# A change to a kernel

A Trainium2 kernel in raw Bass. Each change is traced through the code before it is run; then its result is given, and at the end why.

## The inputs

From the reference program:

~~~python
kernel_name = 'mk_decoder_postln_d4_seqx_r8_a9c818'
~~~

The reference program's inputs, by name, type and shape:

~~~text
x: float32 [16, 64, 128]
ctx_1024: float32 [16, 64, 128]
mask_BxSx1_ff1: float32 [16, 64, 1]
mask_BxS2_bk0: bool [16, 64]
mask_SxS2_bk1: bool [64, 64]
mask_Bx1xSxS2_ik1: int32 [16, 1, 64, 64]
L0_attn_Wq_w: float32 [128, 128]
L0_attn_Wq_b: float32 [128]
L0_attn_Wk_w: float32 [128, 128]
L0_attn_Wk_b: float32 [128]
L0_attn_Wv_w: float32 [128, 128]
L0_attn_Wv_b: float32 [128]
L0_attn_Wo_w: float32 [128, 128]
L0_attn_Wo_b: float32 [128]
L0_attn_Ww_w: float32 [16, 128]
L0_attn_Ww_b: float32 [16]
L0_attn_Wr_w: float32 [16, 128]
L0_attn_Wr_b: float32 [16]
L0_xattn_WQ: float32 [128, 128]
L0_xattn_bQ: float32 [128]
L0_xattn_WK: float32 [128, 128]
L0_xattn_bK: float32 [128]
L0_xattn_WV: float32 [128, 128]
L0_xattn_bV: float32 [128]
L0_xattn_WO: float32 [128, 128]
L0_xattn_bO: float32 [128]
L0_ffn_wqkv: float32 [2, 128, 1536]
L0_ffn_q_scale: float32 [2, 64]
L0_ffn_k_scale: float32 [2, 64]
L0_ffn_wo: float32 [2, 512, 128]
L0_ffn_ln_g: float32 [2, 128]
L0_ffn_ln_b: float32 [2, 128]
L0_ffn_w1: float32 [2, 128, 682]
L0_ffn_b1: float32 [2, 682]
L0_ffn_w2: float32 [2, 341, 128]
L0_ffn_b2: float32 [2, 128]
L1_attn_W_qkv: float32 [384, 128]
L1_xattn_Wq: float32 [128, 128]
L1_xattn_bq: float32 [128]
L1_xattn_Wk: float32 [128, 128]
L1_xattn_bk: float32 [128]
L1_xattn_Wv: float32 [128, 128]
L1_xattn_bv: float32 [128]
L1_xattn_Wo: float32 [128, 128]
L1_xattn_bo: float32 [128]
L1_ffn_scores: float32 [512, 8]
L1_ffn_expert_weights: float32 [512, 2]
L1_ffn_top_experts: int32 [512, 2]
L1_ffn_w1: float32 [128, 1024]
L1_ffn_w2: float32 [1024, 128]
L2_attn_W_in: float32 [128, 128]
L2_attn_b_in: float32 [128]
L2_attn_W_out: float32 [128, 128]
L2_attn_b_out: float32 [128]
L2_attn_decay: float32 []
L2_attn_mix: float32 []
L2_xattn_Wqkv: float32 [128, 384]
L2_xattn_bqkv: float32 [384]
L2_xattn_Wo: float32 [128, 128]
L2_xattn_bo: float32 [128]
L2_ffn_w_router: float32 [16, 128]
L2_ffn_gate_up_proj: float32 [16, 128, 512]
L2_ffn_down_proj: float32 [16, 256, 128]
L2_ffn_w_gate: float32 [256, 128]
L2_ffn_w_up: float32 [256, 128]
L2_ffn_w_down: float32 [128, 256]
L3_attn_W_q: float32 [128, 128]
L3_attn_W_k: float32 [128, 128]
L3_attn_W_v: float32 [128, 128]
L3_attn_W_o: float32 [128, 128]
L3_attn_b_o: float32 [128]
L3_attn_rel_emb: float32 [511, 8]
L3_xattn_Wq: float32 [128, 128]
L3_xattn_Wk: float32 [128, 128]
L3_xattn_Wv: float32 [128, 128]
L3_xattn_Wo: float32 [128, 128]
L3_ffn_Wg: float32 [8, 128]
L3_ffn_W1: float32 [8, 128, 512]
L3_ffn_b1: float32 [8, 512]
L3_ffn_W2: float32 [8, 512, 128]
L3_ffn_b2: float32 [8, 128]
~~~

## The kernel

This version passes the check below. Parts that the changes do not touch are left out, as marked.

~~~python
from contextlib import ExitStack
import numpy as np
import concourse.bass as bass
from concourse import mybir
ALU = mybir.AluOpType
ACT = mybir.ActivationFunctionType
F32 = mybir.dt.float32
I32 = mybir.dt.int32
U8 = mybir.dt.uint8
BF16 = mybir.dt.bfloat16
AX = mybir.AxisListType
P = 128
B, S = 16, 64
TOK = B * S
HALF = TOK // 2
NB = HALF // S
NT = HALF // P
MT = 2 * NT
# ... lines 19 to 23 left out
NE2, NF2 = 16, 256
NE3, NF3 = 8, 512
# ... lines 26 to 50 left out
class Tally:
    def __init__(self):
        self.count = {}
    def __call__(self, sem, n=1):
        self.count[id(sem)] = self.count.get(id(sem), 0) + n
        return self.count[id(sem)]
    def now(self, sem):
        return self.count.get(id(sem), 0)
# ... lines 59 to 157 left out
CHAIN_HALVES = ("dve.sc", "pool.ce", "act.ex", "pe.tu", "act.pt")
# ... lines 159 to 194 left out
def chain_jobs(stages):
    jobs, x_from = {}, -1
    for k, name in enumerate(stages):
# ... lines 198 to 204 left out
        for t in range(MT):
            for s_ in range(2 if name == "x2" else 1):
                for step, h, needs in chain_rows(name, t, s_):
# ... lines 208 to 210 left out
                    for n in needs:
                        own = h if step in CHAIN_HALVES else 1
# ... lines 213 to 218 left out
def chain_plan(stages):
# ... lines 220 to 248 left out
    for _ in jobs:
# ... lines 250 to 283 left out
        out[engine].append((what, name, (2 if name == "x2" else 1) * key[2] + key[3], key[2], key[3], key[4]))
    return out, max(end.values())
MIX0 = ["project", "scale", "state", "mix"]
STATE_BANK = ((4, 5), (3, 7))
BLOCKS = (TOK + NE2 * (P - 1)) // P
BATCHES = [(0, 4), (4, 16), (16, BLOCKS)]
# ... lines 290 to 296 stand in the diff
            gup, down, e3w1, e3w2, out):
    at, width = columns(FIRST + REST)
    eat, ewidth = columns(EARLY)
    n_first = sum(n for _, n in FIRST)
    RAWS, VS_WIDE, VS_NARROW = 3, 6, 4
    slots_x = nc.dram_tensor("slots_x", (BLOCKS * P, P + 1), F32, kind="Internal").ap()
# ... lines 303 to 309 stand in the diff
            return ctx.enter_context(nc.sbuf_tensor(name, shape, dt))
        def sem(name):
# ... lines 312 to 315 left out
        pairs = sb("pairs", [P, 4, HALF])
        X = sb("X", [P, MT, P])
        X1 = sb("X1", [P, MT, P])
        XB_id = sb("XB_id", [P, MT, P + 1])
# ... lines 320 to 331 left out
        ON = sb("ON", [P, 4, 2, P])
# ... lines 333 to 341 left out
        mixed = sb("mixed", [P, 3, P])
# ... lines 343 to 358 left out
        YF = sb("YF", [P, TOK])
# ... lines 360 to 365 left out
        zero = sb("zero", [P, P])
        ones = sb("ones", [P, P])
        tri = sb("tri", [P, P])
        newrow = sb("newrow", [P, NE2, MT])
        steps24 = sb("steps24", [P, BLOCKS + 1])
        full8 = sb("full8", [P, MT])
        slot = sb("slot", [P, MT], I32)
        owner = sb("owner", [P, BLOCKS + 1], I32)
        whose = sb("whose", [P, BLOCKS + 1])
        token_of = sb("token_of", [P, BLOCKS])
        upward = sb("upward", [P, 1])
        blk = sb("blk", [P, 3, NE3])
# ... lines 378 to 384 stand in the diff
        def w(name, a=0, b=None):
            o, n = at[name]
            return W[:, o + a:o + (n if b is None else b)]
# ... lines 388 to 399 left out
        lg, one, two, tmp, sig, gate = (
# ... lines 401 to 404 left out
        before = PM[:, :, :, :].rearrange("p a b q -> p (a b q)")[:, 0:(BLOCKS + 1) * NE2].rearrange("p (j e) -> p j e", e=NE2)
# ... lines 406 to 435 left out
        e2_w = room(0, NE2 * WIDE2, "p (e n) -> p e n", e=NE2)
        e3_w = room(0, NE3 * WIDE3, "p (e n) -> p e n", e=NE3)
        staged_w = [cap[:, 0].rearrange("p b k -> p (b k)"), cap[:, 1].rearrange("p b k -> p (b k)"),
# ... lines 439 to 444 stand in the diff
        H3 = [pairs[:, 1 + i, :] for i in range(3)]
        total_y = YF[:, :].rearrange("p (t n) -> p t n", t=MT)
        back_rows = [X1, HT[:, :, :].rearrange("p (t b) k -> p t (b k)", t=MT)]
        bank = [ctx.enter_context(nc.psum_tensor(f"bank{i}", [P, 512], F32)) for i in range(8)]
        first_in, rest_in, masks_in, f0_in, f1_in, g_in, e2_in, e3_in, wo_in = (sem(n) for n in (
            "first_in", "rest_in", "masks_in", "f0_in", "f1_in", "g_in", "e2_in", "e3_in", "wo_in"))
# ... lines 451 to 454 left out
        pool_init, init_dve, mixed_ready, mixed_full, quad_ready, masked = (sem(n) for n in (
# ... lines 456 to 488 left out
        score_ready, choice_ready, silu_ready, xe_ready, first_staged, xs_ready = (sem(n) for n in (
            "score_ready", "choice_ready", "silu_ready", "xe_ready", "first_staged", "xs_ready"))
# ... lines 491 to 496 stand in the diff
        h3_ready = sem("h3_ready")
        acc_ready, row_added = (sem(n) for n in ("acc_ready", "row_added"))
# ... lines 499 to 523 left out
        def bc(ap, shape, dim):
            return ap.unsqueeze(dim).to_broadcast(shape)
# ... lines 526 to 533 left out
        def _(sp):
# ... lines 535 to 543 left out
            sp.dma_start(X[:, :, :], xtok).then_inc(masks_in, 16)
            sp.dma_start(CT[:, :], ctxT).then_inc(masks_in, 16)
            sp.dma_start(ew2[:, :, :], exw[:, 0:NT, :]).then_inc(masks_in, 16)
            def output_weights(name):
                d, o = P // att[name]["heads"], at[f"{name}.o"][0]
                for c in range(2):
                    own = small[:, o:o + P].rearrange("(h c d) n -> c h d n", c=2, d=d)[c]
                    for b in range(2):
                        sp.dma_start(WO[b * S:(b + 1) * S, att[name]["i"] % 4, b, c, :], own).then_inc(wo_in, 16)
# ... lines 553 to 556 left out
            sp.wait_ge(ot_stored, 8)
            sp.dma_start(big[:, 0:a1], early[:, 0:a1]).then_inc(f0_in, 16)
            sp.dma_start(big[:, a1:a2], early[:, a1:a2]).then_inc(f1_in, 16)
# ... lines 560 to 569 stand in the diff
            for e in range(0, NE2, 4):
                sp.dma_start(e2_w[:, e:e + 4, 0:2 * NF2], gup[e:e + 4].rearrange("e p n -> p e n")).then_inc(e2_in, 16)
                for c in range(2):
# ... lines 573 to 584 left out
            for hh in range(2):
                sp.dma_start(X1[:, NT * hh:NT * hh + NT, :],
                             back_y[HALF * hh:HALF * (hh + 1), :].rearrange("(t p) n -> p t n", p=P)).then_inc(gathered, 16)
            for name in ATT[4:]:
                output_weights(name)
            for t in range(MT):
# ... lines 591 to 594 left out
                for b in (2 * t, 2 * t + 1):
# ... lines 596 to 598 left out
                    for c in range(2):
                        skew = bass.AP(tensor=scratch, offset=b * P * 512 + c * S * 512 + S - 1,
# ... lines 601 to 603 left out
            for e in range(0, NE3, 4):
                sp.dma_start(e3_w[:, e:e + 4, 0:NF3], e3w1[e:e + 4].rearrange("e p n -> p e n")).then_inc(e3_in, 16)
                for c in range(4):
# ... lines 607 to 621 stand in the diff
                if t % 2:
                    sp.wait_ge(restored, 2 * MT + t // 2 + 1)
                else:
                    sp.wait_ge(x_ready, LAST_NORM - MT + t // 2 + 1)
                sp.dma_start(out[:, t:t + 1, :], X[:, t:t + 1, :]).then_inc(out_sent, 16)
            sp.wait_ge(out_sent, 16 * MT)
        @block.tensor
        def _(pe):
# ... lines 630 to 637 left out
            ident = w("ident")
            pe.wait_ge(first_in, 32)
            for step, g in lagged(MIX0, 8):
# ... lines 641 to 644 left out
                if step == "state":
                    pe.wait_ge(vw_ready, due(vw_ready))
                    pe.transpose(fill(2, qT_ready)[:, 0:P], QK[:, j, 0:P], ident).then_inc(qT_full, 1)
                    pe.wait_ge(vj_ready, due(vj_ready))
                    for h in range(2):
                        r = slice(h * S, (h + 1) * S)
                        ps = fill(STATE_BANK[j][h], am_ready)
                        for d in (h, 1 - h):
                            own = slice(d * S, (d + 1) * S)
# ... lines 654 to 656 left out
                if step == "mix":
# ... lines 658 to 660 left out
                    for c in range(8):
                        for d in range(2):
                            own = slice(d * S, (d + 1) * S)
# ... lines 664 to 672 left out
            def x_to_features(src, t, b, used_by, said):
                pe.transpose(fill(b, used_by)[:, 0:P], src[:, t, :], ident).then_inc(said, 1)
            f1_at = {}
            def chain(part):
                at_ = {("x", t): f1_at[t] for t in f1_at if part == 1}
                for step, name, u, t, s_, h in planned[part]["pe"]:
# ... lines 679 to 691 left out
                    if step == "y" and not a:
# ... lines 693 to 708 left out
                        else:
                            pe.transpose(ps[:, 0:P], tile(YF, t), ident).then_inc(y_full, 1)
# ... lines 711 to 766 left out
                    if step == "fo":
                        pe.wait_ge(on_ready, at_["on", t])
                        pe.transpose(fill(BK["fo"], o_ready)[:, 0:P], OB[:, t % 4, :], ident).then_inc(folded, 1)
# ... lines 770 to 794 left out
            def early_logits(x_at):
                pe.wait_ge(xt_ready, x_at)
                ps = fill(0, lg_ready)
                for t in range(EARLY3):
                    last = mm(ps[:, t * NE3:(t + 1) * NE3], tile(XT, t), w("e3.r"), start=True, stop=True)
                last.then_inc(logit_full, 1)
            def early_ranks():
# ... lines 802 to 815 stand in the diff
                    pe.wait_ge(g_in, 16)
                    pe.wait_ge(xt_ready, x_at)
                mm(fill(BK[f"up{c % 2}"], chunk_ready)[:, :], early_w("g.w1", c * P, (c + 1) * P), half(XT, 0),
# ... lines 819 to 825 left out
            def first_ffn():
                for step, l, t, n in local["pe"]:
# ... lines 828 to 890 left out
                    if step == "hn":
                        pe.wait_ge(hn_ready, n + 1)
                        pe.transpose(fill(b_[0], h2_ready)[:, 0:P], res[:, t % 4, :], ident).then_inc(normed, 1)
# ... lines 894 to 908 left out
                    if step == "ag":
                        pe.wait_ge(yf_ready, n + 1)
                        pe.transpose(fill(b_[0], again_used)[:, 0:P], tile(YF, t), ident).then_inc(again_full, 1)
# ... lines 912 to 914 left out
                    if step == "fy":
                        pe.wait_ge(yf_ready, n + 1)
                        pe.transpose(fill(b_[0], y_used)[:, 0:P], tile(YF, t), ident).then_inc(y_full, 1)
# ... lines 918 to 929 left out
            def top1_ffn():
# ... lines 931 to 935 left out
                def take(j):
                    pe.wait_ge(xg_in[0 if j < BATCHES[0][1] else 1], 16 if j < BATCHES[0][1] else 16 * (len(BATCHES) - 1))
                    pe.transpose(fill(j % 2, xe_ready)[:, 0:P], XG[j], ident).then_inc(xe_full, 1)
# ... lines 939 to 952 left out
                pe.wait_ge(one_ready, 1)
# ... lines 954 to 957 left out
                mm(ps[:, 1, :, :], ones[:, :], chosen, start=True, stop=True).then_inc(rank_full, 1)
# ... lines 959 to 966 left out
            def top2_ffn():
                logits("e3.r", NE3, range(MT - 1, MT))
                pe.wait_ge(one_ready, 4)
                ps = fill(7, slot_ready)
                own = slice(2 * EARLY3, 2 * MT)
                incl = two[:, :, :].rearrange("p a b -> p (a b)").rearrange("p (e m) -> p e m", e=NE3)
                ranks = ps[:, 0:(MT - EARLY3) * NE2].rearrange("p (e m) -> p e m", e=NE3)
# ... lines 974 to 977 left out
                mm(fill(5, slot_ready)[:, 0:NE3], ones[:, :], incl[:, :, 2 * MT - 1], start=True, stop=True).then_inc(rank_full, 1)
                pe.wait_ge(one_ready, 5)
# ... lines 980 to 984 left out
                for hh in range(2):
# ... lines 986 to 989 left out
                    last.then_inc(b2_full, 1)
                def take(j):
                    group = [j >= a for a in XG_GROUPS[1:]].count(True)
                    pe.wait_ge(xg3_in[group][0], xg3_in[group][1] + 16 * (XG_GROUPS[group + 1] - XG_GROUPS[group]))
                    pe.transpose(fill(j % 2, xe_ready)[:, 0:P], XG3[j][:, 0:P], ident).then_inc(xe_full, 1)
# ... lines 995 to 1013 left out
            pe.wait_ge(init_dve, 1)
# ... lines 1015 to 1020 left out
        def _(act):
# ... lines 1022 to 1048 left out
            def chain(part):
                for step, name, u, t, s_, h in planned[part]["act"]:
# ... lines 1051 to 1090 left out
                    if step == "x":
# ... lines 1092 to 1096 left out
                        if name == "x3":
                            act.copy(XB[:, t, :], X[:, t, :]).then_inc(xs_ready, 1)
                            act.copy(XK[t // EARLY3][:, t % EARLY3, 0:P], X[:, t, :]).then_inc(xs_ready, 1)
                    if step == "ex" and name == "x3" and t == MT - 1 and h == 1:
                        act.wait_ge(logit_full, 2)
                        act.copy(lg[:, 0:EARLY3, 0:NE3], bank[0][:, 0:EARLY3 * NE3].rearrange("p (t e) -> p t e", t=EARLY3)).then_inc(lg_ready, 1)
# ... lines 1103 to 1187 left out
            def top1_ffn():
# ... lines 1189 to 1192 left out
                def fetch(j):
                    if j >= 4:
                        act.wait_ge(block_full, j - 3)
                    act.copy(first_w[j % 4], big[:, bass.ds(start[j], WIDE2)]).then_inc(first_staged, 1)
# ... lines 1197 to 1202 left out
                act.activation(sig[:, :, :], lg[:, :, :], ACT.Sigmoid).then_inc(score_ready, 1)
                act.wait_ge(one_ready, 2)
                for t in range(MT):
                    act.activation(XB[:, t, :], X[:, t, :], ACT.Copy, scale=col[:, 2, t:t + 1]).then_inc(xs_ready, 1)
                gates(0)
                act.wait_ge(slot_ready, 2)
# ... lines 1209 to 1218 left out
            def top2_ffn():
# ... lines 1220 to 1242 left out
                for hh in range(2):
# ... lines 1244 to 1247 left out
                    for t in (NT * hh + 1, NT * hh + 3):
                        act.wait_ge(rstd_ready, 13 * MT + hh + 1)
                        act.activation(X[:, t, :], total_y[:, t, :], ACT.Identity, bias=veps[:, t, :], scale=rstd[:, t, :]).then_inc(restored, 1)
# ... lines 1251 to 1259 left out
        def _(dve):
            due = Tally()
            def link(ins):
                ins.then_inc(dve_link, 1)
                dve.wait_ge(dve_link, due(dve_link))
            tt, ts, stt = dve.tensor_tensor, dve.tensor_scalar, dve.scalar_tensor_tensor
# ... lines 1266 to 1281 left out
                dve.tensor_copy(next_token[:, 1:P], w("ident", 0, P - 1))
                link(dve.memset(next_token[:, 0:1], 0.0))
                link(dve.memset(next_token[:, S:S + 1], 0.0))
            def fading():
# ... lines 1286 to 1288 left out
                ts(omix[:, :], w("mix"), -1.0, 1.0, ALU.mult, ALU.add).then_inc(init_dve, 1)
            def mask_x0():
# ... lines 1291 to 1295 left out
                ts(c0, c0, BIG, None, ALU.add).then_inc(masked, 1)
            def mask_x2():
# ... lines 1298 to 1300 left out
                ts(c1, c1, -1e9 / att["x2"]["scale"], None, ALU.add).then_inc(masked, 1)
            def mask_x3():
                link(ts(cap3, m_ik[:, :, :], 0.0, BIG, ALU.not_equal, ALU.mult))
                ts(cap3, cap3, -1e9 / att["x3"]["scale"], None, ALU.add).then_inc(masked, 1)
            def rank_tables():
                link(dve.memset(ones[:, :], 1.0))
                link(dve.tensor_tensor_scan(tri[:, :], ones[:, :], w("ident"), 0.0, ALU.mult, ALU.add))
                link(dve.tensor_tensor_scan(steps24[:, :], ones[:, 0:BLOCKS + 1], ones[:, 0:BLOCKS + 1], 0.0, ALU.mult, ALU.add))
                link(ts(full8[:, :], w("down8"), -float(P), float(P * MT), ALU.mult, ALU.add))
                link(dve.tensor_reduce(upward[:, :], tri[:, :], AX.X, ALU.add))
                link(ts(upward[:, :], upward[:, :], -1.0, float(P), ALU.mult, ALU.add))
                link(ts(token_of[:, :], steps24[:, 0:BLOCKS], float(P), upward[:, :], ALU.mult, ALU.add))
# ... lines 1313 to 1322 stand in the diff
                dve.wait_ge(mixed_full, 1)
                dve.tensor_copy(x2b[:, :], bank[2][:, 0:2]).then_inc(quad_ready, 1)
# ... lines 1325 to 1334 left out
            for step, g in lagged(MIX0, 8):
                j = g % 2
                if step == "project":
# ... lines 1338 to 1345 left out
                    ts(SS[:, j, :], SS[:, j, :], 1e-24, None, ALU.max).then_inc(ss0_ready, 1)
                if step == "scale":
# ... lines 1348 to 1357 left out
                    tt(VW[:, j, :].rearrange("p (h d) -> p h d", d=8),
                       Z[:, j, 256:384].rearrange("p (h d) -> p h d", d=8),
                       bc(SG[:, j, 0:16], [P, 16, 8], 2), ALU.mult).then_inc(vw_ready, 1)
                if step == "state":
                    if g >= 2:
                        dve.wait_ge(mix_full, g - 1)
                    for h in range(2):
                        dve.wait_ge(state_full, 2 * g + h + 1)
                        tt(AM[:, j, 4 * h:4 * h + 4, :], bank[STATE_BANK[j][h]][:, 0:4 * S].rearrange("p (s n) -> p s n", s=4),
                           bc(w("blocks", 0, S), [P, 4, S], 1), ALU.mult).then_inc(am_ready, 1)
                    if g in between:
                        between[g]()
            dve.wait_ge(init_dve, 1)
# ... lines 1371 to 1375 left out
            def finish(src, t, first=0):
                i = first + t % 4
                ts(X[:, t, :], src, mv[:, i, 0:1], rstd[:, i, :], ALU.subtract, ALU.mult).then_inc(x_ready, 1)
                norm_at[i] = due(x_ready)
            def own_norm_done(t, first=0):
                if first + t % 4 in norm_at:
                    dve.wait_ge(x_ready, norm_at[first + t % 4])
            def chain(part):
                used = {}
                xt_at = {}
                for step, name, u, t, s_, h in planned[part]["dve"]:
# ... lines 1387 to 1406 left out
                    if step == "sc":
# ... lines 1408 to 1411 left out
                        for b in (h,):
# ... lines 1413 to 1418 left out
                            if a["mask"] is None:
                                link(dve.tensor_reduce(top, sc, AX.X, ALU.max))
                                tt(dst, sc, bc(top, [P, 8, S], 2), ALU.subtract).then_inc(centered, 1)
# ... lines 1422 to 1435 left out
                            dve.tensor_reduce(top, dst, AX.X, ALU.max).then_inc(mx_ready, 1)
# ... lines 1437 to 1446 left out
                    if step == "re":
# ... lines 1448 to 1461 left out
                        elif name == "gelu":
                            dve.wait_ge(ew_ready, 1)
                            stt(out_, bank[BK["y"]][:, 0:P], ew[:, t:t + 1], X[:, t, :], ALU.mult, ALU.add).then_inc(y_used, 1)
# ... lines 1465 to 1481 left out
                        if step == "re" and t == MT - 1:
                            early_slots()
# ... lines 1484 to 1495 stand in the diff
                by_e = lambda v: v.rearrange("p (e t k) -> p e t k", e=NE3, k=2)
                dve.wait_ge(rank_full, 2)
                link(tt(by_e(place), by_e(bank[0][:, 0:n]), hot[:, early, :, :].rearrange("p t k e -> p e t k"), ALU.mult))
                link(dve.tensor_reduce(slotf[:, 0:2 * EARLY3], place.rearrange("p (e m) -> p m e", e=NE3), AX.X, ALU.add))
                dve.tensor_copy(slot3[:, 0:2 * EARLY3], slotf[:, 0:2 * EARLY3]).then_inc(slot_ready, 1)
            def first_ffn():
# ... lines 1502 to 1511 left out
                for step, l, t, n in local["dve"]:
# ... lines 1513 to 1517 left out
                    if step == "r1":
# ... lines 1519 to 1521 left out
                        ts(ss[:, t, :], ss[:, t, :], 1e-24, None, ALU.max).then_inc(ss_ready, 1)
# ... lines 1523 to 1532 left out
                    if step == "zq":
# ... lines 1534 to 1536 left out
                        tt(zr, zr, bc(rn[:, t, 0:8], [P, 8, S], 2), ALU.mult).then_inc(zr_ready, 1)
                    if step == "min":
# ... lines 1539 to 1541 left out
                        tt(sm[:, t % 2, :].rearrange("p (h k) -> p h k", h=8),
                           bank[LOCAL_BANK["sc"][0]][:, :].rearrange("p (h k) -> p h k", h=8),
                           bc(w("causal"), [P, 8, S], 1), ALU.min).then_inc(f_capped, 1)
# ... lines 1545 to 1586 left out
            def choose_first(dst, src, n, table, own=slice(0, MT), top=0):
                size = [P, own.stop - own.start, n]
                at, best, seen = tmp[:, own, 0:n], col[:, top, own], col[:, 1, own]
                link(dve.tensor_reduce(best, src, AX.X, ALU.max))
                link(tt(at, src, bc(best, size, 2), ALU.is_equal))
                link(tt(at, at, bc(table, size, 1), ALU.mult))
                link(dve.tensor_reduce(seen, at, AX.X, ALU.max))
                return tt(dst, at, bc(seen, size, 2), ALU.is_equal)
            def top1_ffn():
                dve.wait_ge(logit_full, 1)
                dve.tensor_copy(lg[:, :, :], bank[6][:, 0:MT * NE2].rearrange("p (t e) -> p t e", t=MT)).then_inc(lg_ready, 1)
                dve.wait_ge(lg_ready, 1)
                choose_first(one[:, :, :], lg[:, :, :], NE2, w("down16")).then_inc(one_ready, 1)
                dve.wait_ge(one_ready, 1)
                dve.wait_ge(score_ready, 1)
                link(tt(gate[:, :, :], one[:, :, :], sig[:, :, :], ALU.mult))
                dve.tensor_reduce(col[:, 2, :], gate[:, :, :], AX.X, ALU.add).then_inc(one_ready, 1)
                dve.wait_ge(rank_full, 1)
                upto, count = bank[7][:, 0:P], bank[7][:, P:2 * P]
                flat = lambda v: v.rearrange("p a b -> p (a b)")
# ... lines 1607 to 1619 left out
                ts(slot[:, :], col[:, 3, :], -1.0, None, ALU.add).then_inc(slot_ready, 1)
# ... lines 1621 to 1623 left out
                ts(owner[:, :], whose[:, :], float(NE2 - 1), float(WIDE2), ALU.min, ALU.mult).then_inc(slot_ready, 1)
# ... lines 1625 to 1638 left out
                def result(j):
                    dve.wait_ge(block_full, j + 1)
                    dve.tensor_copy(YB[j], bank[6 + j % 2][:, 0:P]).then_inc(block_ready, 1)
                for i in range(BLOCKS + 4):
                    for lag, work in ((4, result), (2, hidden), (0, copied)):
                        if 0 <= i - lag < BLOCKS:
                            work(i - lag)
# ... lines 1646 to 1654 stand in the diff
                link(choose_first(one8, l8, NE3, w("down8"), late, 2))
                link(stt(l8, one8, -BIG, l8, ALU.mult, ALU.add))
                link(choose_first(two8, l8, NE3, w("down8"), late))
                dve.wait_ge(one_ready, 3)
                flat = lambda v: v.rearrange("p a b -> p (a b)")
                dve.tensor_tensor_scan(flat(two[:, :, :]), flat(newrow[:, :, :]), flat(one[:, :, :]), 0.0, ALU.mult,
                                       ALU.add).then_inc(one_ready, 1)
                tt(col[:, 3, :], col[:, 0, :], col[:, 2, :], ALU.subtract).then_inc(lg_ready, 1)
                dve.wait_ge(rank_full, 3)
                n = (MT - EARLY3) * NE2
                place = flat(sig[:, :, :])[:, n:2 * n]
                by_e = lambda v: v.rearrange("p (e t k) -> p e t k", e=NE3, k=2)
                link(tt(by_e(place), by_e(bank[7][:, 0:n]), hot[:, late, :, :].rearrange("p t k e -> p e t k"), ALU.mult))
                link(dve.tensor_reduce(slotf[:, MT:2 * MT], place.rearrange("p (e m) -> p m e", e=NE3), AX.X, ALU.add))
# ... lines 1669 to 1674 stand in the diff
                link(dve.tensor_tensor_scan(until, ones[:, 0:NE3], need, 0.0, ALU.mult, ALU.add))
                over, start_of = (PM[:, :, :, :].rearrange("p a b q -> p (a b q)")[:, i * BLOCKS3 * NE3:(i + 1) * BLOCKS3 * NE3].rearrange(
                    "p (j e) -> p j e", e=NE3) for i in range(2))
                link(tt(over, bc(until, [P, BLOCKS3, NE3], 1), bc(steps24[:, 0:BLOCKS3], [P, BLOCKS3, NE3], 2), ALU.is_lt))
                link(tt(start_of, over, bc(until, [P, BLOCKS3, NE3], 1), ALU.mult))
                link(dve.tensor_reduce(whose[:, 0:BLOCKS3], over, AX.X, ALU.add))
                ts(owner[:, 0:BLOCKS3], whose[:, 0:BLOCKS3], float(NE3 - 1), float(WIDE3), ALU.min, ALU.mult)
# ... lines 1682 to 1688 stand in the diff
                link(ts(col[:, 5, :], col[:, 4, :], 1.0, None, ALU.add))
                link(dve.reciprocal(col[:, 5, :], col[:, 5, :]))
                link(tt(col[:, 6, :], col[:, 5, :], col[:, 4, :], ALU.mult))
                g8 = gate[:, :, 0:NE3]
# ... lines 1693 to 1727 stand in the diff
                    for t in range(NT * hh, NT * hh + NT):
                        last = stt(total_y[:, t, :], back_rows[k][:, t, :], col[:, 5 + k, t:t + 1], total_y[:, t, :], ALU.mult, ALU.add)
                    last.then_inc(row_added, 1)
# ... lines 1731 to 1733 left out
                for hh in range(2):
                    own = slice(NT * hh, NT * hh + NT)
# ... lines 1736 to 1741 left out
                    ts(rstd[:, own, :], mv[:, own, 1:2], EPS, None, ALU.add).then_inc(var_ready, 1)
                    dve.wait_ge(score_ready, 3 + hh)
                    stt(veps[:, own, :], mv[:, own, 0:1], -1.0, rstd[:, own, :], ALU.mult, ALU.mult).then_inc(rstd_ready, 1)
                    for t in range(NT * hh, NT * hh + NT, 2):
                        ts(X[:, t, :], total_y[:, t, :], mv[:, t, 0:1], rstd[:, t, :], ALU.subtract, ALU.mult).then_inc(x_ready, 1)
            chain(0)
            link(rotary(0))
            link(rotary(1))
            first_ffn()
            chain(1)
# ... lines 1752 to 1758 stand in the diff
        def _(pool):
            due = Tally()
            def link(ins):
                ins.then_inc(pool_link, 1)
                pool.wait_ge(pool_link, due(pool_link))
            tt, ts = pool.tensor_tensor, pool.tensor_scalar
# ... lines 1765 to 1770 left out
            pool.memset(ON[:, :, :, :], 0.0).then_inc(zeroed, 1)
# ... lines 1772 to 1787 left out
            def chain(part):
                normed = [name for name in CHAINS[part] if name != "g"]
                first = due.now(x_ready)
                for step, name, u, t, s_, h in planned[part]["pool"]:
                    if step == "xb":
                        k = normed.index(name)
                        if k:
                            pool.wait_ge(x_ready, first + (k - 1) * MT + t + 1)
                        if name == "top1":
                            pool.wait_ge(gathered, 16 * 2)
                        if name == "x0":
                            link(ts(XB[:, t, :], w("x0.bo"), m_tok[:, t:t + 1], None, ALU.mult))
                            tt(XB[:, t, :], X[:, t, :], XB[:, t, :], ALU.add).then_inc(xb_ready, 1)
                        else:
                            b = w("Abo") if name == "a0" else w("ema.bout") if name == "ema" else X1[:, t, :] if name == "top1" else w(
                                f"{name}.bo")
                            tt(XB[:, t, :], X[:, t, :], b, ALU.add).then_inc(xb_ready if name in ATT else xtail_ready, 1)
                    if step == "kv":
                        pool.wait_ge(k_copied, due(k_copied))
                        quad = quad16[:, :] if name != "x2" else quad32[:, 4 * s_:4 * s_ + 4]
                        tt(keys(u), bc(KS[:, u % 4, :], [P, 4, P], 1), bc(quad, [P, 4, P], 2), ALU.mult).then_inc(k_split, 1)
                    if step == "ce":
# ... lines 1810 to 1812 left out
                        tt(v, v, bc(mx[:, slot, :], [P, 8, S], 2), ALU.subtract).then_inc(pcentered, 1)
# ... lines 1814 to 1816 left out
                if part == 2:
                    pool.wait_ge(slot_ready, 3)
                    pool.wait_ge(e3_in, 16 * 12)
                    sent(0, 2 * EARLY3)
                due(x_ready, MT * len(normed))
            def sent(a, b):
                for m in range(a, b):
# ... lines 1824 to 1826 left out
                    pool.indirect_dma_start(slots3_x, bass.IndirectOffsetOnAxis(ap=slot3[:, m:m + 1], axis=0), row, None).then_inc(scattered, 16)
            def first_ffn():
                var_before = due.now(var_ready)
                due(var_ready, 3 * MT)
                for step, l, t, n in local["pool"]:
# ... lines 1832 to 1837 left out
                    if step == "zk":
# ... lines 1839 to 1841 left out
                        tt(zk, zk, bc(rn[:, t, 8:16], [P, 8, S], 2), ALU.mult).then_inc(zk_ready, 1)
                    if step == "ce":
                        pool.wait_ge(f_mx, n + 1)
                        v = sm[:, t % 2, :].rearrange("p (h k) -> p h k", h=8)
                        tt(v, v, bc(mx[:, t % 2, :], [P, 8, S], 2), ALU.subtract).then_inc(f_centered, 1)
                    if step == "pn":
                        pool.wait_ge(sum_ready, n + 1)
                        v = PR(t).rearrange("p (g k) -> p g k", g=8)
                        tt(v, v, bc(mx[:, 2 + t % 2, :], [P, 8, S], 2), ALU.mult).then_inc(pn_ready, 1)
# ... lines 1851 to 1859 left out
            tt(ew[:, :].unsqueeze(2), ew2[:, :, 0:1], ew2[:, :, 1:2], ALU.add).then_inc(ew_ready, 1)
            chain(1)
            pool.wait_ge(slot_ready, 1)
            pool.wait_ge(e2_in, 16 * 14)
            for t in range(MT):
# ... lines 1865 to 1870 stand in the diff
                pool.indirect_dma_start(back_y, bass.IndirectOffsetOnAxis(ap=token_of[:, j:j + 1].bitcast(I32), axis=0), YB[j],
                                        None).then_inc(y_stored, 16)
            chain(2)
            pool.wait_ge(slot_ready, 4)
            sent(2 * EARLY3, 2 * MT)
            for j in range(BLOCKS3):
# ... lines 1877 to 1879 left out
def tables():
# ... lines 1881 to 1894 left out
    two = lambda a: np.concatenate([a, a], 0)
# ... lines 1896 to 1919 left out
def kernel(**inputs):
# ... lines 1921 to 1944 left out
    for l in range(2):
        b1 = i["L0_ffn_b1"][l]
# ... lines 1947 to 1966 left out
    two = lambda v: cat([v, v], 0)
# ... lines 1968 to 1985 left out
    for n, a in arrays.items():
        arrays[n] = a = np.ascontiguousarray(a)
        args.append(nc.dram_tensor(n, a.shape, mybir.dt.from_np(a.dtype), kind="ExternalInput").ap())
# ... lines 1989 to 1992 left out
~~~

## The check

Each version is built for the chip and then run in the instruction-level simulator with its race detector on. The run must end, and the outputs must be finite and agree with the reference within bounds. A version can fail by a data race, a semaphore race, a deadlock, NaN or inf, wrong values, a read of memory that it has not written, or a refusal by the build. The simulator fills memory that was never written with NaN and refuses most reads of bytes that still belong to an earlier tile. The race detector takes semaphore waits and drains, with what follows from them, as order. Queue order serves between TensorE's matmuls and transposes, except in the row-tile case below; on another engine it does not order a compute instruction's write after an earlier compute instruction's read, whatever the distance. It also counts as data races, when nothing orders them, two engines on one PSUM bank and 32-partition quadrant, reads included; two matmuls from different row tiles of one tiling mode into one bank and quadrant; and two Pool instructions in which different Q7 cores both read or both write the same 16 partitions, the cores being counted from each operand's start partition. A wait on an engine's compute instruction covers its earlier compute instructions. Most reads of SBUF or PSUM bytes last written under another tensor's name are refused, padding included.

## Change 1, to the kernel above

~~~diff
--- before.py
+++ after.py
@@ -290,7 +290,9 @@
 WIDE2 = 3 * NF2
 BLOCKS3 = (2 * TOK + NE3 * (P - 1)) // P
 WIDE3 = 2 * NF3 + 4
-ROWS3 = NE3 * TOK + BLOCKS3 * P
+REGION3 = TOK + P
+ROWS3 = NE3 * REGION3 + BLOCKS3 * P
+SPARE3 = (BLOCKS3 + NE3) * P
 EARLY3 = MT // 2
 XG_GROUPS = [0, 1, 2, 3, 6, 10, BLOCKS3]
 def decoder(nc, small, early, xperm, xtok, ctxT, mrow, mcol, mtok, pad_rows, att_rows, ik_rows, exw,
@@ -303,7 +305,7 @@
     back_y = nc.dram_tensor("back_y", (TOK + BLOCKS * P, P), F32, kind="Internal").ap()
     slots3_flat = nc.dram_tensor("slots3_x", (ROWS3 * (P + 1),), F32, kind="Internal").ap()
     slots3_x = slots3_flat.rearrange("(r n) -> r n", n=P + 1)
-    back3_y = nc.dram_tensor("back3_y", (2 * TOK + ROWS3, P), F32, kind="Internal").ap()
+    back3_y = nc.dram_tensor("back3_y", (2 * TOK + SPARE3, P), F32, kind="Internal").ap()
     scratch = nc.dram_tensor("rel_scratch", (MB, P * 512), F32, kind="Internal")
     with ExitStack() as ctx:
         def sb(name, shape, dt=F32):
@@ -378,7 +380,8 @@
         slotf = sb("slotf", [P, 2 * MT])
         slot3 = sb("slot3", [P, 2 * MT], I32)
         b1s = sb("b1s", [P, 3, 4])
-        fill3 = sb("fill3", [P, ROWS3 // P])
+        padf = sb("padf", [P, NE3])
+        pad3 = sb("pad3", [P, NE3], I32)
         first3 = sb("first3", [P, BLOCKS3], I32)
         base3 = sb("base3", [P, NE3])
         trim = sb("trim", [P, P])
@@ -439,6 +442,8 @@
                     Q[:, :, :, :].rearrange("p a c q -> p (a c q)")[:, 0:2 * NF3]]
         XK = [VX32[:, :, :, :].rearrange("p a h d -> p (a h d)")[:, 0:EARLY3 * (P + 1)].rearrange("p (t n) -> p t n", t=EARLY3),
               HT[:, :, :].rearrange("p b k -> p (b k)")[:, 0:EARLY3 * (P + 1)].rearrange("p (t n) -> p t n", t=EARLY3)]
+        pads = [ON[:, :, :, :].rearrange("p t b n -> p (t b n)")[:, e * (P + 1):(e + 1) * (P + 1)] for e in range(NE3 - 1)] + [
+            mixed[:, :, :].rearrange("p j n -> p (j n)")[:, 0:P + 1]]
         hot = one[:, :, :].rearrange("p a b -> p (a b)").rearrange("p (e t k) -> p t k e", e=NE3, k=2)
         XG3 = [pr[:, :, :, :, :].rearrange("p z i b k -> p (z i b k)")[:, i * (P + 1):(i + 1) * (P + 1)] for i in range(15)] + [
             sm[:, :, :].rearrange("p z n -> p (z n)")[:, i * (P + 1):(i + 1) * (P + 1)] for i in range(BLOCKS3 - 15)]
@@ -491,6 +496,7 @@
         lg_ready, one_ready, slot_ready, mid_ready, block_ready = (sem(n) for n in (
             "lg_ready", "one_ready", "slot_ready", "mid_ready", "block_ready"))
         scattered, y_stored, gathered, token_in = (sem(n) for n in ("scattered", "y_stored", "gathered", "token_in"))
+        padded = gathered
         xg_in = [sem(f"xg_in{i}") for i in range(2)]
         xg3_in = [(xg_in[0], 16), (xg_in[1], 16 * (len(BATCHES) - 1)), (f0_in, 16), (f1_in, 16), (g_in, 16), (token_in, 16)]
         b2_full, h3_full, staged = (sem(n) for n in ("b2_full", "h3_full", "staged"))
@@ -560,10 +566,10 @@
             sp.dma_start(big[:, a2:ewidth], early[:, a2:ewidth]).then_inc(g_in, 16)
             sp.wait_ge(pool_init, 5)
             sp.dma_start(slots_x[:, 0:P].rearrange("(i p) n -> p i n", p=P), bc(zero[:, :], [P, BLOCKS, P], 1)).then_inc(e2_in, 16)
-            sp.dma_start(slots3_x[:, 0:P].rearrange("(i p) n -> p i n", p=P), bc(zero[:, :], [P, ROWS3 // P, P], 1)).then_inc(e3_in, 16)
+            sp.dma_start(slots3_x[NE3 * REGION3:, 0:P].rearrange("(i p) n -> p i n", p=P), bc(zero[:, :], [P, BLOCKS3, P], 1)).then_inc(e3_in, 16)
             sp.wait_ge(gelu_done, 1)
             sp.wait_ge(x_ready, 5 * MT + 1)
-            sp.dma_start(slots3_x[:, P:P + 1].rearrange("(i p) n -> p i n", p=P), fill3[:, :].unsqueeze(2),
+            sp.dma_start(slots3_x[NE3 * REGION3:, P:P + 1].rearrange("(i p) n -> p i n", p=P), token_of[:, 0:BLOCKS3].unsqueeze(2),
                          allow_slow_non_contiguous=True).then_inc(e3_in, 16)
             sp.dma_start(slots_x[:, P:P + 1].rearrange("(i p) n -> p i n", p=P), token_of[:, :].unsqueeze(2),
                          allow_slow_non_contiguous=True).then_inc(e2_in, 16)
@@ -607,15 +613,24 @@
                     sp.dma_start(e3_w[:, e:e + 4, NF3 + c * P:NF3 + (c + 1) * P], e3w2[e:e + 4, c * P:(c + 1) * P, :].rearrange(
                         "e p n -> p e n")).then_inc(e3_in, 16)
             sp.wait_ge(slot_ready, 5)
-            first = [sp.value_load(first3[0:1, j:j + 1], min_val=0, max_val=(ROWS3 - P) * (P + 1)) for j in range(BLOCKS3)]
+            last_row = (ROWS3 - P) * (P + 1)
+            def rows_at(start):
+                return slots3_flat[bass.ds(start, P * (P + 1))].rearrange("(p n) -> p n", n=P + 1)
+            for e in range(NE3):
+                sp.dma_start(rows_at(sp.value_load(pad3[0:1, e:e + 1], min_val=0, max_val=last_row)), pads[e]).then_inc(padded, 16)
+            sp.wait_ge(slot_ready, 6)
+            first = [sp.value_load(first3[0:1, j:j + 1], min_val=0, max_val=last_row) for j in range(4)]
             sp.wait_ge(scattered, 16 * MT * 3)
+            sp.wait_ge(padded, 16 * (2 + NE3))
             for j in range(BLOCKS3):
                 group = [j >= a for a in XG_GROUPS[1:]].count(True)
-                sp.dma_start(XG3[j], slots3_flat[bass.ds(first[j], P * (P + 1))].rearrange("(p n) -> p n", n=P + 1)).then_inc(xg3_in[group][0], 16)
+                sp.dma_start(XG3[j], rows_at(first[j])).then_inc(xg3_in[group][0], 16)
+                if j + 4 < BLOCKS3:
+                    first.append(sp.value_load(first3[0:1, j + 4:j + 5], min_val=0, max_val=last_row))
             sp.wait_ge(y_stored, 16 * (BLOCKS + BLOCKS3))
             for hh in range(2):
                 for k in range(2):
-                    a = k * (TOK + ROWS3) + HALF * hh
+                    a = k * (TOK + SPARE3) + HALF * hh
                     sp.dma_start(back_rows[k][:, NT * hh:NT * hh + NT, :],
                                  back3_y[a:a + HALF, :].rearrange("(t p) n -> p t n", p=P)).then_inc(rel_back[2 * hh + k], 16)
             for t in range(MT):
@@ -802,14 +817,11 @@
                 pe.wait_ge(one_ready, 3)
                 due(slot_ready)
                 ps = fill(0, slot_ready)
-                ranks = ps[:, 0:EARLY3 * NE2].rearrange("p (e t k) -> p e t k", e=NE3, k=2)
-                mm(ranks, tri[:, :], hot[:, 0:EARLY3, :, :].rearrange("p t k e -> p e t k"), start=True, stop=False)
-                ranks = ps[:, 0:EARLY3 * NE2].rearrange("p (e m) -> p m e", e=NE3)
-                for m in range(2 * EARLY3 - 1):
-                    n = 2 * EARLY3 - 1 - m
-                    own = hot[:, m // 2, m % 2, :]
-                    mm(ranks[:, m + 1:, :], ones[:, :], bc(own, [P, n, NE3], 1), start=False, stop=False)
-                mm(ps[:, 0:EARLY3 * NE2].rearrange("p (e m) -> p e m", e=NE3), ident, bc(base3[:, :], [P, NE3, 2 * EARLY3], 2),
+                incl = two[:, :, :].rearrange("p a b -> p (a b)").rearrange("p (e m) -> p e m", e=NE3)
+                ranks = ps[:, 0:EARLY3 * NE2].rearrange("p (e m) -> p e m", e=NE3)
+                mm(ranks, ident, bc(base3[:, :], [P, NE3, 2 * EARLY3], 2), start=True, stop=False)
+                mm(ranks, ones[:, :], incl[:, :, 0:2 * EARLY3], start=False, stop=False)
+                mm(ranks.rearrange("p e (t k) -> p e t k", k=2), trim[:, :], hot[:, 0:EARLY3, :, :].rearrange("p t k e -> p e t k"),
                    start=False, stop=True).then_inc(rank_full, 1)
             def gelu_up(c, x_at):
                 if c == 0:
@@ -1313,10 +1325,8 @@
                 ts(token_of[:, :].bitcast(I32), token_of[:, :], float(TOK - P), None, ALU.add)
                 ts(XB_id[:, :, P].bitcast(I32), full8[:, :], upward[:, :], None, ALU.add)
                 link(tt(trim[:, :], tri[:, :], ones[:, :], ALU.subtract))
-                link(ts(base3[:, :], w("down8"), -float(TOK), float(TOK * NE3 - 1), ALU.mult, ALU.add))
-                link(dve.tensor_tensor_scan(fill3[:, :], ones[:, 0:ROWS3 // P], ones[:, 0:ROWS3 // P], 0.0, ALU.mult, ALU.add))
-                link(ts(fill3[:, :], fill3[:, :], float(P), upward[:, :], ALU.mult, ALU.add))
-                ts(fill3[:, :].bitcast(I32), fill3[:, :], float(TOK - P), None, ALU.add)
+                link(ts(base3[:, :], w("down8"), -float(REGION3), float(REGION3 * NE3 - 1), ALU.mult, ALU.add))
+                link(ts(padf[:, :], w("down8"), -float(P), upward[:, :], ALU.mult, ALU.add))
                 link(dve.memset(newrow[:, :, :], 1.0))
                 link(dve.memset(newrow[:, :, 0:1], 0.0))
             def query_bias():
@@ -1484,12 +1494,17 @@
             early = slice(0, EARLY3)
             def early_first():
                 l8, one8 = lg[:, early, 0:NE3], hot[:, early, 0, :]
+                dve.memset(hot[:, EARLY3:MT, :, :], 0.0).then_inc(init_dve, 1)
                 dve.wait_ge(lg_ready, 2)
                 link(choose_first(one8, l8, NE3, w("down8"), early, 2))
                 stt(l8, one8, -BIG, l8, ALU.mult, ALU.add).then_inc(lg_ready, 1)
             def early_second():
                 dve.wait_ge(lg_ready, 3)
-                choose_first(hot[:, early, 1, :], lg[:, early, 0:NE3], NE3, w("down8"), early).then_inc(one_ready, 1)
+                flat = lambda v: v.rearrange("p a b -> p (a b)")
+                link(choose_first(hot[:, early, 1, :], lg[:, early, 0:NE3], NE3, w("down8"), early))
+                dve.wait_ge(init_dve, 3)
+                dve.tensor_tensor_scan(flat(two[:, :, :]), flat(newrow[:, :, :]), flat(one[:, :, :]), 0.0, ALU.mult,
+                                       ALU.add).then_inc(one_ready, 1)
             def early_slots():
                 n = EARLY3 * NE2
                 place = sig[:, :, :].rearrange("p a b -> p (a b)")[:, 0:n]
@@ -1646,9 +1661,8 @@
             def top2_ffn():
                 late = slice(EARLY3, MT)
                 l8, one8, two8 = lg[:, late, 0:NE3], hot[:, late, 0, :], hot[:, late, 1, :]
-                dve.memset(newrow[:, 1:NE2:2, 0:1], 1.0).then_inc(init_dve, 1)
-                ts(XK[1][:, :, P].bitcast(I32), XB_id[:, late, P].bitcast(I32), float(TOK + ROWS3), None, ALU.add).then_inc(init_dve, 1)
-                dve.wait_ge(init_dve, 3)
+                ts(XK[1][:, :, P].bitcast(I32), XB_id[:, late, P].bitcast(I32), float(TOK + SPARE3), None, ALU.add).then_inc(init_dve, 1)
+                dve.wait_ge(init_dve, 4)
                 dve.wait_ge(logit_full, 3)
                 dve.tensor_copy(l8, bank[6][:, EARLY3 * NE3:MT * NE3].rearrange("p (t e) -> p t e", t=MT - EARLY3)).then_inc(lg_ready, 1)
                 dve.wait_ge(lg_ready, 4)
@@ -1669,6 +1683,8 @@
                 dve.tensor_copy(slot3[:, MT:2 * MT], slotf[:, MT:2 * MT]).then_inc(slot_ready, 1)
                 dve.wait_ge(rank_full, 4)
                 count = bank[5][:, 0:NE3]
+                link(tt(padf[:, :], count, base3[:, :], ALU.add))
+                ts(pad3[:, :], padf[:, :], 1.0, float(P + 1), ALU.add, ALU.mult).then_inc(slot_ready, 1)
                 need, until, more = blk[:, 0, :], blk[:, 1, :], flat(sig[:, :, :])[:, 0:NE3 * MT].rearrange("p (e i) -> p e i", e=NE3)
                 link(tt(more, bc(count, [P, NE3, MT], 2), bc(full8[:, :], [P, NE3, MT], 1), ALU.is_gt))
                 link(dve.tensor_reduce(need, more, AX.X, ALU.add))
@@ -1682,7 +1698,7 @@
                 firstf = token_of[:, 0:BLOCKS3]
                 link(dve.tensor_reduce(firstf, start_of, AX.X, ALU.max))
                 link(tt(firstf, steps24[:, 0:BLOCKS3], firstf, ALU.subtract))
-                link(ts(whose[:, 0:BLOCKS3], whose[:, 0:BLOCKS3], float(TOK), -float(P), ALU.mult, ALU.add))
+                link(ts(whose[:, 0:BLOCKS3], whose[:, 0:BLOCKS3], float(REGION3), -float(P), ALU.mult, ALU.add))
                 link(stt(firstf, firstf, float(P), whose[:, 0:BLOCKS3], ALU.mult, ALU.add))
                 ts(first3[:, :], firstf, float(P + 1), None, ALU.mult).then_inc(slot_ready, 1)
                 dve.wait_ge(score_ready, 2)
@@ -1693,35 +1709,35 @@
                 link(tt(g8, hot[:, :, 0, :], bc(col[:, 5, :], [P, MT, NE3], 2), ALU.mult))
                 link(tt(two[:, :, 0:NE3], hot[:, :, 1, :], bc(col[:, 6, :], [P, MT, NE3], 2), ALU.mult))
                 tt(g8, g8, two[:, :, 0:NE3], ALU.add).then_inc(one_ready, 1)
-                dve.wait_ge(slot_ready, 5)
+                dve.wait_ge(slot_ready, 6)
                 start = []
                 def owner_of(j):
                     start.append(dve.value_load(owner[0:1, j:j + 1], min_val=0, max_val=(NE3 - 1) * WIDE3))
-                for j in range(5):
-                    owner_of(j)
-                for hh in range(2):
-                    dve.wait_ge(b2_full, hh + 1)
-                    tt(total_y[:, NT * hh:NT * hh + NT, :], bank[hh][:, :].rearrange("p (t n) -> p t n", t=NT),
-                       X[:, NT * hh:NT * hh + NT, :], ALU.add).then_inc(acc_ready, 1)
-                for j in range(5, 12):
-                    owner_of(j)
-                dve.wait_ge(e3_in, 16 * 12)
-                link(dve.tensor_copy(e3_w[:, :, 2 * NF3:WIDE3], w("e3.b1").rearrange("p (e c) -> p e c", e=NE3)))
                 def fetch(j):
                     if j >= 3:
                         dve.wait_ge(block_full, BLOCKS + j - 2)
                     dve.tensor_copy(b1s[:, j % 3, :], big[:, 2 * NF3:][:, bass.ds(start[j], 4)])
                     dve.tensor_copy(staged_w[j % 3], big[:, bass.ds(start[j], 2 * NF3)]).then_inc(staged, 1)
+                dve.wait_ge(e3_in, 16 * 12)
+                link(dve.tensor_copy(e3_w[:, :, 2 * NF3:WIDE3], w("e3.b1").rearrange("p (e c) -> p e c", e=NE3)))
+                for j in range(3):
+                    owner_of(j)
+                    fetch(j)
+                for hh in range(2):
+                    dve.wait_ge(b2_full, hh + 1)
+                    tt(total_y[:, NT * hh:NT * hh + NT, :], bank[hh][:, :].rearrange("p (t n) -> p t n", t=NT),
+                       X[:, NT * hh:NT * hh + NT, :], ALU.add).then_inc(acc_ready, 1)
+                for j in range(3, 12):
+                    owner_of(j)
                 def result(j):
                     dve.wait_ge(block_full, BLOCKS + j + 1)
                     dve.tensor_copy(YB[j], bank[4 + j % 2][:, 0:P]).then_inc(block_ready, 1)
-                for i in range(BLOCKS3 + 3):
+                for i in range(3, BLOCKS3 + 3):
                     if i < BLOCKS3:
                         fetch(i)
-                    if i + 12 < BLOCKS3:
-                        owner_of(i + 12)
-                    if i >= 3:
-                        result(i - 3)
+                    if i + 9 < BLOCKS3:
+                        owner_of(i + 9)
+                    result(i - 3)
                 dve.wait_ge(acc_ready, 2)
                 def add_rows(hh, k):
                     dve.wait_ge(rel_back[2 * hh + k], 32 * MB // 4 + 16)
@@ -1752,7 +1768,8 @@
             top1_ffn()
             link(rel_rows())
             mask_x3()
-            ts(XK[0][:, :, P].bitcast(I32), XB_id[:, 0:EARLY3, P].bitcast(I32), float(TOK + ROWS3), None, ALU.add)
+            dve.memset(newrow[:, 1:NE2:2, 0:1], 1.0).then_inc(init_dve, 1)
+            ts(XK[0][:, :, P].bitcast(I32), XB_id[:, 0:EARLY3, P].bitcast(I32), float(TOK + SPARE3), None, ALU.add)
             chain(2)
             top2_ffn()
         @block.gpsimd
@@ -1865,6 +1882,10 @@
                 pool.wait_ge(xs_ready, t + 1)
                 pool.indirect_dma_start(slots_x, bass.IndirectOffsetOnAxis(ap=slot[:, t:t + 1], axis=0), XB_id[:, t, :],
                                         None).then_inc(scattered, 16)
+            pool.memset(ON[:, :, :, :], 0.0)
+            link(pool.memset(mixed[:, 0:2, :], 0.0))
+            for e in range(NE3):
+                ts(pads[e][:, P:P + 1].bitcast(I32), padf[:, e:e + 1], float(TOK + SPARE3), None, ALU.add)
             pool.wait_ge(token_in, 16)
             for j in range(BLOCKS):
                 pool.wait_ge(block_ready, j + 1)
~~~

### Trace

1. Hunks in order.
   - Constants: `REGION3 = 1152`, `ROWS3 = 8*1152 + 23*128 = 12160`, `SPARE3 = 31*128 = 3968`.
   - `back3_y` shrinks to 2048+3968 rows.
   - SBUF: `fill3` (87 columns) goes; `padf` and `pad3` (8 columns each) come.
   - `pads`: seven views of `ON`, one of `mixed`. `padded` aliases `gathered`.
   - SP: `slots3_x` is zeroed only from row 9216, and its id column now comes from `token_of[:, 0:BLOCKS3]`.
   - SP: eight pad stores, `slot_ready` 5 then 6, rolling register loads.
   - PE: `early_ranks` is three matmuls in bank 0.
   - DVE tables: new `base3`, new `padf`.
   - DVE early: `hot` late half cleared, scan into `two`, `init_dve` 3.
   - `top2_ffn`: `init_dve` 4, `pad3`, new region stride, the first three fetches moved ahead of the `b2_full` waits.
   - DVE main: the `newrow` memset moves before `chain(2)`.
   - Pool: clears `ON` and `mixed`, writes pad ids.

2. Table values. `tri` row p sums to 128-p, so `upward` = p. `down8` is 8-e, since the old `base3` gave 1024e-1. The new `base3` = 1152e-1 and `padf` = -128(8-e)+p. Adding TOK+SPARE3 = 4992 gives pad ids 3968..4991. Tail ids are TOK+128j+p, 1024..3967 for j up to 22. Second-choice rows start at 4992. The three ranges are disjoint and end at 6015, inside `back3_y`'s 6016 rows.

3. Is every gathered row written? Expert e has count c ≤ 1024, scattered to rows 1152e..1152e+c-1. Its pad starts at `(count + base3 + 1)*129`, row 1152e+c, and runs 128 rows, ending by 1152(e+1). A partial block reads at most c+127 rows, so it is covered. An unused block has `whose` = 8 and starts at 9216 + 128(j-used), inside the zeroed 2944 rows. The largest offset is 12032*129 = 1552128, below 2^24 and equal to `last_row`. No unwritten row is read.

4. Early ranks. `incl` totals tiles 0..m over all partitions. `trim` = tri - ones removes tile m's total and adds its prefix. `base3` comes through `ident` with start=True over all 64 columns, and the other two accumulate on the same columns. Result: base3 + inclusive rank, row 1152e for the first token. The (e m) layout matches `by_e(place)` with n = 64.

5. Scan resets. `flat(one)` in expert order has 16 entries per expert, while `newrow` resets every 8. `memset(newrow[:, 1:NE2:2, 0:1], 1.0)` removes the odd resets, and comes after top-1's use. Counts: init_dve was 1, newrow makes 2, the hot clear 3, `XK[1]` 4. The waits for 3 and 4 agree. Late writes to `one` follow the early scan's read through PE: PE waits one_ready 3, and DVE waits rank_full 2 in `early_slots`. The same path protects `two`.

6. Does the additional slot_ready step free bank 5 too soon? `fill(5, slot_ready)` falls due at 5, which is now the `pad3` increment, while `tt(more, bc(count...))` still reads bank 5 afterwards. Printed later PE work needs one_ready 5, staged weights or XG loads. one_ready 5 and the staged copies come after the linked `more`, and the loads need slot_ready 6. No bank conflict follows on the printed path.

7. `gathered`: two X1 loads give 32, which Pool awaits in the top1 tail. Pads go out after slot_ready 5, downstream of that wait, and 16*(2+8) = 160 is the full total. One wait cannot be met by other increments.

8. Pad buffers. `ON` holds 1024 columns and seven views need 903; `mixed` is cleared for 256 and 129 are read. The link after the `mixed` memset also covers the `ON` memset. Pool's later chain work reaches DVE and then SP, ordering the ids before the stores and Pool's `padf` read before DVE's rewrite. Whether `ON` is live in `chain(2)` is in left-out lines.

9. Moved fetches: j = 0..2 need e3_in 192 and owner, whose write precedes slot_ready 6. The e3 count is zero fill, id fill, 2 + 8 weight loads = 12. `start` grows 0..2, 3..11, then i+9 = 12..22 for i = 3..13, so every fetch has its register. `acc_ready` depends on nothing after it, hence no cycle. The third staging area is `Q`; left-out readers of it between b2 and fetch cannot be checked.

10. `token_of` has a new reader: SP's id-column DMA, completing only on `e3_in`. DVE later overwrites those 23 columns: `firstf = token_of[:, 0:BLOCKS3]`, `tensor_reduce(firstf, ...)`. The old source `fill3` was never rewritten. Which wait joins them?
    - DVE's own `wait_ge(e3_in, 16 * 12)` stands after the `firstf` writes.
    - Pool's `wait_ge(e3_in, 16 * 12)` is at the end of `chain(2)`, after its planned chain steps, followed only by scatters. DVE's printed waits before `firstf` (lg_ready, init_dve, logit_full, one_ready, rank_full) come from PE, ACT or DVE, none shown behind it.
    - The older `slots_x` reader was covered: Pool waits e2_in 16*14 before the top-1 scatters.

11. Could that e2_in wait cover the e3 DMA, issued just before on SP's queue? The Trainium skill's DMA page says that, within one queue of one SDMA engine, a later descriptor's completion means an earlier one has finished reading. Physically the read is probably over long before. The same page makes the DMA's own completion semaphore the ordering a kernel author has, and the check counts semaphore waits and drains. The DMA's own full count is not awaited on DVE's path, so the pair is unordered in the printed code.

12. Values, addresses, counts and liveness come out consistent. The weak place is DVE's `firstf` write over `token_of` against SP's id-column read, with the only DVE wait on e3_in coming too late. Queue-order credit in the detector, or a left-out wait, would clear it. The forecast is a data race, held with moderate confidence.

Verdict before the run: it fails with a data race (chance of passing: 48 in 100).

### Result

The version passed the check. It also gave the right result on a Trainium2 chip.

## Why change 1 passed

A near version failed with a semaphore race:

~~~text
SemaphoreRace: SP (I-235) increments semaphore 107:e3_in from 192 to 208 and is not ordered after Pool (I-15198)'s wait for it >= 192, which can be met by SP (I-213) (incremented it to 48), SP (I-214) (incremented it to 64), SP (I-215) (incremented it to 80), SP (I-216) (incremented it to 96), SP (I-217) (incremented it to 112), SP (I-218) (incremented it to 128), SP (I-219) (incremented it to 144), SP (I-220) (incremented it to 160), SP (I-221) (incremented it to 176), SP (I-222) (incremented it to 192) and also by SP (I-214) (incremented it to 64), SP (I-215) (incremented it to 80), SP (I-216) (incremented it to 96), SP (I-217) (incremented it to 112), SP (I-218) (incremented it to 128), S [cut]
~~~

From that version to this one:

~~~diff
--- before.py
+++ after.py
@@ -497,4 +497,5 @@
             "lg_ready", "one_ready", "slot_ready", "mid_ready", "block_ready"))
         scattered, y_stored, gathered, token_in = (sem(n) for n in ("scattered", "y_stored", "gathered", "token_in"))
+        padded = gathered
         xg_in = [sem(f"xg_in{i}") for i in range(2)]
         xg3_in = [(xg_in[0], 16), (xg_in[1], 16 * (len(BATCHES) - 1)), (f0_in, 16), (f1_in, 16), (g_in, 16), (token_in, 16)]
@@ -617,9 +618,9 @@
                 return slots3_flat[bass.ds(start, P * (P + 1))].rearrange("(p n) -> p n", n=P + 1)
             for e in range(NE3):
-                sp.dma_start(rows_at(sp.value_load(pad3[0:1, e:e + 1], min_val=0, max_val=last_row)), pads[e]).then_inc(e3_in, 16)
+                sp.dma_start(rows_at(sp.value_load(pad3[0:1, e:e + 1], min_val=0, max_val=last_row)), pads[e]).then_inc(padded, 16)
             sp.wait_ge(slot_ready, 6)
             first = [sp.value_load(first3[0:1, j:j + 1], min_val=0, max_val=last_row) for j in range(4)]
             sp.wait_ge(scattered, 16 * MT * 3)
-            sp.wait_ge(e3_in, 16 * (12 + NE3))
+            sp.wait_ge(padded, 16 * (2 + NE3))
             for j in range(BLOCKS3):
                 group = [j >= a for a in XG_GROUPS[1:]].count(True)
~~~

The riskiest choice is the semaphore that counts the eight pad stores. Pool's `pool.wait_ge(e3_in, 16 * 12)` ends `chain(2)`, and the scatters that follow it report through `scattered`, which SP awaits after issuing the pads. The printed lines show nothing that places the pads after Pool's wait.

The near version put the pads on `e3_in`. The message names the increment from 192 to 208, which is the first pad, against Pool's wait for 192. A pad's partial increments could fill the count while an earlier load is unfinished. That rule comes from the message, and the Trainium skill's DMA page gives the same arithmetic for DMAs sharing a semaphore.

Here `padded = gathered` and `.then_inc(padded, 16)` move the pads away. `gathered` holds 32 from the two `X1` loads, and Pool's `pool.wait_ge(gathered, 16 * 2)` comes in the top1 tail. Its result feeds `x3`, then the ranks, and SP issues the pads only after `slot_ready` 5. SP's final wait is for 16 * (2 + 8) = 160, the full total.

`token_of` is also safe. The e3 id DMA is followed on SP's queue by the e2 id DMA, and Pool waits for `e2_in` at 16 * 14 before the top-1 scatters, long before DVE writes `firstf`. That this closes the pair for the detector is likely.

The trace in hindsight. Step 11 went wrong. It named the closing path, Pool's `e2_in` wait at 16*14, and then dismissed it because the e3 DMA's "own full count is not awaited on DVE's path". Only an earlier read had to be finished before DVE's write. The DMA page guarantees exactly that when a later descriptor of the same queue and engine completes. Both id DMAs are issued by SP, each with 128 partitions slowest, so by the page's rule both use the same 16 engines. The count is full: zero fill, id fill and 4 * 3 weight loads make 14. The page's warning concerns a DMA that reads what an earlier one wrote, which is a different hazard. Step 10 named Pool's `e2_in` wait but credited it only to the `slots_x` reader, and for the e3 DMA it weighed only waits on `e3_in`. Step 12 then ranked the pair as a race.

Step 7 was right and closed the real risk of this change, though it did not ask why the pads avoid `e3_in`.

To carry over. When DVE overwrites a DMA's source, look also for an awaited full count of a later DMA on the same queue and engines, which covers the earlier read. When new DMAs reuse a semaphore, check that they are ordered after every earlier wait on it, or after the increments that the wait counts.
